# A change to a kernel

A Trainium2 kernel in Tile for eight cores. Each change is traced through the code before it is run; then its result is given, and at the end why.

## The reference

~~~python
import numpy as np
import jax
import jax.numpy as jnp
def _softmax(x, axis=-1):
    return jax.nn.softmax(x, axis=axis)
def _gelu(x):
    return jax.nn.gelu(x, approximate=True)
def _silu(x):
    return jax.nn.silu(x)
def _sigmoid(x):
    return jax.nn.sigmoid(x)
def _layernorm(x, axis=-1, eps=1e-05):
    m = jnp.mean(x, axis=axis, keepdims=True)
    v = jnp.var(x, axis=axis, keepdims=True)
    return (x - m) / jnp.sqrt(v + eps)
def _scatter_add(tgt, idx, src, axis=0):
    return tgt.at[idx].add(src)
def _segment_sum(src, seg, n):
    return jax.ops.segment_sum(src, seg, n)
kernel_name = 'mk_xattn_ffn_d1_seqx_r8_9e84fe'
def setup_float32(seed: int=0):
    np.random.seed(seed)
    _w = jnp.asarray
    def _rec_inputs():
        import jax
        import jax.numpy as jnp
        _rk = jax.random.key(0)
        x = -0.0003929 + 0.9999 * jax.random.normal(jax.random.fold_in(_rk, 1), (4, 256, 256), jnp.float32)
        _lenS = 256 - jax.random.randint(jax.random.fold_in(_rk, 7), (4,), 0, max(1, 256 // 4) + 1, jnp.int32)
        _lenS2 = 256 - jax.random.randint(jax.random.fold_in(_rk, 8), (4,), 0, max(1, 256 // 4) + 1, jnp.int32)
        _ctx_1024P = jax.random.normal(jax.random.fold_in(_rk, 11), (4, 16, 128), jnp.float32)
        _ctx_1024c = jax.random.dirichlet(jax.random.fold_in(_rk, 511), 0.3 * jnp.ones((16,), jnp.float32), (4, 256))
        _ctx_1024t = jnp.einsum('bsk,bkd->bsd', _ctx_1024c, _ctx_1024P)
        _ctx_1024t = _ctx_1024t * jax.lax.rsqrt(jnp.mean(jnp.square(_ctx_1024t)) + 1e-12) * 0.953939
        ctx_1024 = 0.000227908 + 0.99994 * (_ctx_1024t + 0.3 * jax.random.normal(jax.random.fold_in(_rk, 611), (4, 256, 128), jnp.float32))
        return (x, ctx_1024)
    x, ctx_1024 = _rec_inputs()
    def _L0_xattn_setup():
        import jax, jax.numpy as jnp
        import numpy as np
        EPS = 1e-05
        def rmsnorm(x, g, eps=EPS):
            var = jnp.mean(jnp.square(x), axis=-1, keepdims=True)
            return x * jax.lax.rsqrt(var + eps) * g
        key = jax.random.key(0)
        ks = jax.random.split(key, 8)
        B, Sq, Skv = (2, 512, 64)
        dim, cdim, H, D = (256, 128, 16, 128)
        inner = H * D
        s = lambda f: 1.0 / np.sqrt(f)
        return {'hidden_states': jax.random.normal(ks[0], (B, Sq, dim), jnp.float32), 'encoder_hidden_states': jax.random.normal(ks[1], (B, Skv, cdim), jnp.float32), 'Wq': jax.random.normal(ks[2], (dim, inner), jnp.float32) * s(dim), 'Wk': jax.random.normal(ks[3], (cdim, inner), jnp.float32) * s(cdim), 'Wv': jax.random.normal(ks[4], (cdim, inner), jnp.float32) * s(cdim), 'Wo': jax.random.normal(ks[5], (inner, dim), jnp.float32) * s(inner), 'gq': jnp.ones((D,), jnp.float32), 'gk': jnp.ones((D,), jnp.float32)}
    _L0_xattn_all = _L0_xattn_setup()
    _L0_xattn_in = {k: v for k, v in _L0_xattn_all.items() if k in ('Wq', 'Wk', 'Wv', 'Wo', 'gq', 'gk')}
    del _L0_xattn_all
    def _L0_ffn_setup():
        import jax, jax.numpy as jnp
        import numpy as np
        DIM = 256
        HIDDEN = 1024
        GROUP = 64
        def _ternary_weight(w, group_size):
            wb = w.astype(jnp.bfloat16)
            wg = wb.reshape(-1, group_size)
            scale = jnp.clip(jnp.mean(jnp.abs(wg), axis=-1, keepdims=True), 1e-08, None)
            q = jnp.clip(jnp.round(wg / scale), -1.0, 1.0)
            qs = (q * scale).reshape(w.shape).astype(w.dtype)
            return w + jax.lax.stop_gradient(qs - w)
        def _rms_norm(x):
            eps = jnp.asarray(jnp.finfo(x.dtype).eps, x.dtype)
            ms = jnp.mean(jnp.square(x), axis=-1, keepdims=True)
            return x * jax.lax.rsqrt(ms + eps)
        key = jax.random.key(0)
        k_x, k_fc, k_proj = jax.random.split(key, 3)
        x = jax.random.normal(k_x, (4, 512, DIM), dtype=jnp.float32)
        W_fc = jax.random.normal(k_fc, (HIDDEN, DIM), dtype=jnp.float32) / np.sqrt(DIM)
        W_proj = jax.random.normal(k_proj, (DIM, HIDDEN), dtype=jnp.float32) / np.sqrt(HIDDEN)
        return {'x': x, 'W_fc': W_fc, 'W_proj': W_proj}
    _L0_ffn_all = _L0_ffn_setup()
    _L0_ffn_in = {k: v for k, v in _L0_ffn_all.items() if k in ('W_fc', 'W_proj')}
    del _L0_ffn_all
    return {'x': x, 'ctx_1024': ctx_1024, 'L0_xattn_Wq': _L0_xattn_in['Wq'], 'L0_xattn_Wk': _L0_xattn_in['Wk'], 'L0_xattn_Wv': _L0_xattn_in['Wv'], 'L0_xattn_Wo': _L0_xattn_in['Wo'], 'L0_xattn_gq': _L0_xattn_in['gq'], 'L0_xattn_gk': _L0_xattn_in['gk'], 'L0_ffn_W_fc': _L0_ffn_in['W_fc'], 'L0_ffn_W_proj': _L0_ffn_in['W_proj']}
def reference_float32(x, ctx_1024, L0_xattn_Wq, L0_xattn_Wk, L0_xattn_Wv, L0_xattn_Wo, L0_xattn_gq, L0_xattn_gk, L0_ffn_W_fc, L0_ffn_W_proj):
    import jax
    import jax.numpy as jnp
    def _L0_xattn_ref(hidden_states, encoder_hidden_states, Wq, Wk, Wv, Wo, gq, gk):
        import jax, jax.numpy as jnp
        import numpy as np
        EPS = 1e-05
        def rmsnorm(x, g, eps=EPS):
            var = jnp.mean(jnp.square(x), axis=-1, keepdims=True)
            return x * jax.lax.rsqrt(var + eps) * g
        B, Sq, _ = hidden_states.shape
        Skv = encoder_hidden_states.shape[1]
        D = gq.shape[0]
        H = Wq.shape[1] // D
        scale = 1.0 / np.sqrt(D)
        q = (hidden_states @ Wq).reshape(B, Sq, H, D)
        k = (encoder_hidden_states @ Wk).reshape(B, Skv, H, D)
        v = (encoder_hidden_states @ Wv).reshape(B, Skv, H, D)
        q = rmsnorm(q, gq)
        k = rmsnorm(k, gk)
        scores = jnp.einsum('bqhd,bkhd->bhqk', q, k) * scale
        attn = jax.nn.softmax(scores, axis=-1)
        out = jnp.einsum('bhqk,bkhd->bqhd', attn, v)
        out = out.reshape(B, Sq, H * D)
        return out @ Wo
    def _L0_ffn_ref(x, W_fc, W_proj):
        import jax, jax.numpy as jnp
        import numpy as np
        DIM = 256
        HIDDEN = 1024
        GROUP = 64
        def _ternary_weight(w, group_size):
            wb = w.astype(jnp.bfloat16)
            wg = wb.reshape(-1, group_size)
            scale = jnp.clip(jnp.mean(jnp.abs(wg), axis=-1, keepdims=True), 1e-08, None)
            q = jnp.clip(jnp.round(wg / scale), -1.0, 1.0)
            qs = (q * scale).reshape(w.shape).astype(w.dtype)
            return w + jax.lax.stop_gradient(qs - w)
        def _rms_norm(x):
            eps = jnp.asarray(jnp.finfo(x.dtype).eps, x.dtype)
            ms = jnp.mean(jnp.square(x), axis=-1, keepdims=True)
            return x * jax.lax.rsqrt(ms + eps)
        w1 = _ternary_weight(W_fc, GROUP)
        h = jnp.einsum('bsd,hd->bsh', x, w1)
        h = jnp.square(jax.nn.relu(h))
        hn = _rms_norm(h)
        w2 = _ternary_weight(W_proj, GROUP)
        return jnp.einsum('bsh,dh->bsd', hn, w2)
    x = x + _L0_xattn_ref(_layernorm(x, axis=-1), ctx_1024, L0_xattn_Wq, L0_xattn_Wk, L0_xattn_Wv, L0_xattn_Wo, L0_xattn_gq, L0_xattn_gk)
    x = x + _L0_ffn_ref(_layernorm(x, axis=-1), L0_ffn_W_fc, L0_ffn_W_proj)
    return x
_drawn_inputs = setup_float32
def setup_float32(seed=0):
    import zlib
    import numpy as np
    out = dict(_drawn_inputs(seed))
    spreads = {'L0_xattn_gq': (1.0, 0.2), 'L0_xattn_gk': (1.0, 0.2)}
    factors = {}
    for name, (base, spread) in spreads.items():
        noise = np.random.default_rng([zlib.crc32(name.encode()), seed]).standard_normal(out[name].shape)
        drawn = base * np.exp(spread * noise) if base else spread * noise
        out[name] = jnp.asarray(drawn.astype(out[name].dtype))
    for name, factor in factors.items():
        out[name] = (out[name] * factor).astype(out[name].dtype)
    return out
def setup_inputs():
    return {k: jnp.asarray(v).astype(jnp.bfloat16) for k, v in setup_float32(0).items()}
def reference(**inputs):
    out = reference_float32(**{k: v.astype(jnp.float32) for k, v in inputs.items()})
    return jax.tree.map(lambda v: v.astype(jnp.bfloat16), out)
~~~

## The kernel

This version passes the check below.

~~~python
import numpy as np
import concourse.bass as bass
import concourse.tile as tile
from concourse import mybir
from concourse.libnrt import (
    PhysicalAddress,
    get_dma_mask_from_physical,
    logical_to_physical_core_id,
)
F32 = mybir.dt.float32
BF16 = mybir.dt.bfloat16
ACT = mybir.ActivationFunctionType
OP = mybir.AluOpType
AX = mybir.AxisListType
ET = mybir.EngineType
ALL = ("core_a", "core_b", "hbm")
BATCH = ("core_a", "core_b")
GROUP = [list(range(8))]
P = 128
def input_shard_spec():
    return {
        "x": (BATCH, None, None),
        "ctx_1024": (BATCH, None, None),
        "L0_xattn_Wq": (None, "hbm"),
        "L0_xattn_Wk": (None, "hbm"),
        "L0_xattn_Wv": (None, "hbm"),
        "L0_xattn_Wo": ("hbm", None),
        "L0_ffn_W_fc": (ALL, None),
        "L0_ffn_W_proj": (None, ALL),
    }
def _peer(arm, rank):
    lg = arm.logical - arm.logical % 8 + rank
    phys = logical_to_physical_core_id(lg, arm.node_id_4, trn_type="TRN2")
    pa = PhysicalAddress.from_phys(phys)
    return pa, get_dma_mask_from_physical(arm.pa.phys, phys)
def _weight_sends(arm, cc, wg):
    rank = arm.logical % 8
    taken, sends = 0, []
    for q in sorted((q for q in range(8) if q != rank), key=lambda q: (q // 4 == rank // 4)):
        pa, mask = _peer(arm, q)
        free = [e for e in range(16) if (mask & ~taken) >> e & 1][:2]
        engines = sum(1 << e for e in free)
        assert len(free) == 2
        taken |= engines
        sends.append(bass.RemoteDMATransfer(
            dma_engine_mask=engines, src=wg[:, 0, :],
            dst=bass.Dst(wg[:, rank ^ q, :], rid=pa.rid, pnc=pa.pnc, write_sem=cc.sems[0].sem)))
    return sends
def _inc_to_rank0(rank):
    return 0 if rank == 0 else 16 if rank < 4 else 8
def kernel(tc, ins, outs):
    nc = tc.nc
    x, ctx = ins["x"], ins["ctx_1024"]
    Wq, Wk, Wv, Wo = (ins["L0_xattn_" + k] for k in ("Wq", "Wk", "Wv", "Wo"))
    gq, gk = ins["L0_xattn_gq"], ins["L0_xattn_gk"]
    Wfc, Wproj = ins["L0_ffn_W_fc"], ins["L0_ffn_W_proj"]
    out = outs[0]
    V, S, T, G = nc.vector, nc.scalar, nc.tensor, nc.gpsimd
    from contextlib import ExitStack
    with ExitStack() as es:
        sb = es.enter_context(tc.sbuf_pool(name="sb", bufs=1))
        pp = es.enter_context(tc.psum_pool(name="pp", bufs=8))
        def bank(name, shape, dt=F32):
            return pp.tile(shape, dt, name=name, tag="b")
        def st(name, shape, dt=BF16):
            return sb.tile(shape, dt, name=name)
        x_sb = st("x_sb", [P, 2, 256])
        c_sb = st("c_sb", [P, 2, 128])
        wq_sb = st("wq_sb", [P, 2, 1024])
        wk_sb = st("wk_sb", [P, 1024])
        wv_sb = st("wv_sb", [P, 1024])
        wo_sb = st("wo_sb", [P, 8, 256])
        wf_sb = st("wf_sb", [P, 512])
        g_sb = st("g_sb", [P, 2])
        wg = st("wg", [P, 8, 512])
        wmine = st("wmine", [P, 512])
        recv = st("recv", [P, 256])
        part = st("part", [P, 256])
        gat = st("gat", [P, 8, 256])
        es.enter_context(tc.manual_schedule(
            engines={ET.PE, ET.Activation, ET.DVE, ET.Pool, ET.SP}))
        nc.sync.dma_start(out=c_sb[:], in_=ctx[0].rearrange("(c p) d -> p c d", p=P))
        S.dma_start(out=x_sb[:], in_=x[0].rearrange("(t p) d -> p t d", p=P))
        nc.sync.dma_start(out=wk_sb[:], in_=Wk[:, :])
        wqv = Wq.rearrange("(c p) n -> p c n", p=P)
        for g in range(2):
            nc.sync.dma_start(out=wq_sb[:, :, g * 512:(g + 1) * 512],
                              in_=wqv[:, :, g * 512:(g + 1) * 512])
        S.preload_act_table_set("natural_log_exp_and_others")
        ident = st("ident", [P, P])
        ones = st("ones", [P, P])
        selw = st("selw", [P, 240])
        back = st("back", [P, 8, P])
        epsk = st("epsk", [P, 1], F32)
        epsq = st("epsq", [P, 1], F32)
        G.memset(ones[:], 1.0)
        G.affine_select(out=ident[:], in_=ones[:], pattern=[[-1, P]], compare_op=OP.is_equal,
                        fill=0.0, base=0, channel_multiplier=1)
        G.dma_start(out=g_sb[:, 0:1], in_=gq.rearrange("(p o) -> p o", o=1))
        G.dma_start(out=g_sb[:, 1:2], in_=gk.rearrange("(p o) -> p o", o=1))
        nc.sync.dma_start(out=wf_sb[:, 0:256], in_=Wfc[:, :])
        nc.sync.dma_start(out=wf_sb[:, 256:512].rearrange("p (t h) -> p t h", t=2),
                          in_=Wproj.rearrange("(t p) h -> p t h", p=P))
        nc.sync.dma_start(out=wv_sb[:], in_=Wv[:, :])
        nc.sync.dma_start(out=wo_sb[:], in_=Wo.rearrange("(h p) n -> p h n", p=P))
        G.affine_select(out=back[:], in_=ones[:].unsqueeze(1).broadcast_to([P, 8, P]),
                        pattern=[[-16, 8], [0, P]], compare_op=OP.is_equal,
                        fill=0.0, base=0, channel_multiplier=1)
        v_sb = st("v_sb", [P, 2, 8, 129])
        G.memset(v_sb[:, :, :, 128:129], 1.0)
        warm = st("warm", [P, 512])
        V.memset(warm[:], 0.0)
        V.memset(selw[:], 0.0)
        V.memset(selw[:, 112:128], 1.0)
        V.memset(epsk[:], 1e-5)
        V.memset(epsq[:], 65536.0 * 128 * 1e-10)
        half = nc.vector.partition_id() % 2
        cT = st("cT", [P, 256])
        pw = bank("pw", [P, 512])
        def spin(n):
            for _ in range(n):
                T.matmul(pw[:], warm[:, 0:P], warm[:], start=True, stop=True)
        spin(5)
        ps = bank("ps_c", [P, 256], BF16)
        for c in range(2):
            T.transpose(ps[:, c * P:(c + 1) * P], c_sb[:, c, :], ident[:])
        V.tensor_copy(cT[:], ps[:])
        spin(2)
        xsum = st("xsum", [P, 2], F32)
        xj = st("xj", [P, 2, 256])
        xn = st("xn", [P, 2, 256])
        for t in range(2):
            S.activation(xj[:, t, :], x_sb[:, t, :], ACT.Copy, accum_out=xsum[:, t:t + 1])
        for t in range(2):
            slot = 1 - half if t == 0 else half
            V.tensor_scalar(xn[:, bass.ds(slot, 1), :], x_sb[:, t:t + 1, :], 256.0, xsum[:, t:t + 1],
                            OP.mult, OP.subtract)
        xT = st("xT", [P, 2, 2, P])
        sqx = st("sqx", [P, 2, 2, P])
        kraw = st("kraw", [P, 8, 256])
        sqk = st("sqk", [P, 8, 256])
        kT = st("kT", [P, 8, 256])
        pbs = st("pbs", [P, 8, 256])
        qraw = st("qraw", [P, 2, 8, P])
        sqq = st("sqq", [P, 2, 8, P])
        qT = st("qT", [P, 2, 8, P])
        gg = st("gg", [P, 1], F32)
        rk = st("rk", [P, 256], F32)
        rkb = st("rkb", [P, 256])
        rq = st("rq", [P, 2, P], F32)
        rqb = st("rqb", [P, 2, P])
        pT = st("pT", [P, 2, 8, 2, P])
        on = st("on", [P, 2, 8, P])
        oT = st("oT", [P, 2, 8, P])
        rc = st("rc", [P, 2, 8], F32)
        HG = [(0, 3), (3, 6), (6, 8)]
        tl = {}
        def sel(h):
            return selw[:, 112 - 16 * h:240 - 16 * h]
        def x_tr(t, evac=True):
            psx = tl["psx", t] = bank("psx", [P, 2, P], BF16)
            for c in range(2):
                T.transpose(psx[:, c, :], xn[:, t, c * P:(c + 1) * P], ident[:])
            if evac:
                x_ev(t)
        def x_ev(t):
            V.tensor_copy(xT[:, t], tl["psx", t][:])
        def x_sq(t):
            G.tensor_scalar(sqx[:, t], xT[:, t], 0.5e-5, None, OP.mult)
            G.tensor_tensor(sqx[:, t], sqx[:, t], xT[:, t], OP.mult)
        def k_mm(j):
            pk = tl["pk", j] = bank("pk", [P, 2, 256])
            for i in range(2):
                h = 2 * j + i
                T.matmul(pk[:, i, :], wk_sb[:, h * P:(h + 1) * P], cT[:], start=True, stop=True)
        def k_raw(j):
            hs = slice(2 * j, 2 * j + 2)
            S.copy(kraw[:, hs, :], tl["pk", j][:])
        def k_sq(j):
            hs = slice(2 * j, 2 * j + 2)
            V.tensor_tensor(sqk[:, hs, :], kraw[:, hs, :], kraw[:, hs, :], OP.mult)
        def k_sel(j):
            if j == 0:
                tl["psk2"] = bank("psk2", [P, 256])
            for h in (2 * j, 2 * j + 1):
                T.matmul(tl["psk2"][:], sel(h), sqk[:, h, :], start=h == 0, stop=h == 7)
        def k_rs():
            S.activation(rk[:], tl["psk2"][:], ACT.Ln, bias=epsk[:], scale=1.0 / 128)
            S.activation(rkb[:], rk[:], ACT.Exp, scale=-0.5)
        def k_back(j):
            pb = tl["pbk", j] = bank("pbk", [P, 2, 256])
            for i in range(2):
                T.matmul(pb[:, i, :], back[:, 2 * j + i, :], rkb[:], start=True, stop=True)
        def k_scale(j):
            hs = slice(2 * j, 2 * j + 2)
            V.scalar_tensor_tensor(kT[:, hs, :], tl["pbk", j][:], gg[:], kraw[:, hs, :],
                                   OP.mult, OP.mult)
        def k_pbs(j):
            hs = slice(2 * j, 2 * j + 2)
            S.activation(pbs[:, hs, :], tl["pbk", j][:], ACT.Copy, scale=gg[:])
        def k_scale_s(j):
            hs = slice(2 * j, 2 * j + 2)
            V.tensor_tensor(kT[:, hs, :], pbs[:, hs, :], kraw[:, hs, :], OP.mult)
        def q_mm(t, g):
            pq = tl["pq", t, g] = bank("pq", [P, 4, P])
            for j in range(4):
                h = 4 * g + j
                for c in range(2):
                    T.matmul(pq[:, j, :], wq_sb[:, c, h * P:(h + 1) * P], xT[:, t, c, :],
                             start=c == 0, stop=c == 1)
        def q_raw(t, g):
            S.copy(qraw[:, t, 4 * g:4 * g + 4, :], tl["pq", t, g][:])
        def q_sq(t, g, eng):
            gs = slice(4 * g, 4 * g + 4)
            eng.tensor_tensor(sqq[:, t, gs, :], qraw[:, t, gs, :], qraw[:, t, gs, :], OP.mult)
        def q_sel(t, g):
            if g == 0:
                tl["psq2", t] = bank("psq2", [P, P])
                for c in range(2):
                    T.matmul(tl["psq2", t][:], ones[:], sqx[:, t, c, :], start=c == 0, stop=False)
            for h in range(4 * g, 4 * g + 4):
                T.matmul(tl["psq2", t][:], sel(h), sqq[:, t, h, :], start=False, stop=h == 7)
        def q_rs(t):
            S.activation(rq[:, t], tl["psq2", t][:], ACT.Ln, bias=epsq[:])
            S.activation(rqb[:, t], rq[:, t], ACT.Exp, scale=-0.5)
        def q_back(t, g):
            pb = tl["pbq", t, g] = bank("pbq", [P, 4, P])
            for j in range(4):
                T.matmul(pb[:, j, :], back[:, 4 * g + j, :], rqb[:, t], start=True, stop=True)
        def q_scale(t, g):
            gs = slice(4 * g, 4 * g + 4)
            V.tensor_tensor(qT[:, t, gs, :], tl["pbq", t, g][:], qraw[:, t, gs, :], OP.mult)
        def v_mm(c, s):
            pv = tl["pv", c, s] = bank("pv", [P, 4, P])
            T.matmul(pv[:], cT[:, c * P:(c + 1) * P], wv_sb[:, s * 512:(s + 1) * 512],
                     start=True, stop=True)
        def v_ev(c, s, eng):
            dst = v_sb[:, c, 4 * s:4 * s + 4, 0:128]
            if eng is S:
                S.copy(dst, tl["pv", c, s][:])
            else:
                V.tensor_copy(dst, tl["pv", c, s][:])
        def s_mm(t, j):
            pS = tl["pS", t, j] = bank("pS", [P, 2, 2, P])
            for i in range(2):
                h = 2 * j + i
                for c in range(2):
                    T.matmul(pS[:, i, c, :], kT[:, h, c * P:(c + 1) * P], qT[:, t, h, :],
                             start=True, stop=True)
        def s_exp(t, j):
            S.activation(pT[:, t, 2 * j:2 * j + 2], tl["pS", t, j][:], ACT.Exp)
        pe = st("pe", [P, 256])
        nmx = st("nmx", [P, 1], F32)
        def flag():
            G.tensor_tensor(gab[:], g_sb[:, 0:1], g_sb[:, 1:2], OP.mult)
            G.tensor_tensor(gab[:], gab[:], gab[:], OP.mult)
            G.tensor_reduce(gmx[:], gab[:], AX.C, OP.max)
            G.tensor_scalar(gflag[:], gmx[:], 25.0, None, OP.is_gt)
        def true_max(t):
            for h in range(8):
                sn = bank("sn", [P, 256])
                T.matmul(sn[:], qT[:, t, h, :], kT[:, h, :], start=True, stop=True)
                V.tensor_reduce(nmx[:], sn[:], AX.X, OP.max)
                V.tensor_scalar(nmx[:], nmx[:], -1.0, None, OP.mult)
                S.activation(pe[:], sn[:], ACT.Exp, bias=nmx[:])
                pn = bank("pn", [P, 2, P], BF16)
                for c in range(2):
                    T.transpose(pn[:, c, :], pe[:, c * P:(c + 1) * P], ident[:])
                V.tensor_copy(pT[:, t, h], pn[:])
        def guard():
            with tc.If(unsafe != 0):
                true_max(0)
                true_max(1)
                for k in range(3):
                    av(0, k)
                    o_norm(0, k)
                    o_tr(0, k)
                    o_ev(0, k, V)
                    wo(0, k)
                S.copy(part[:], tl["po", 0][:])
        def av(t, k):
            a, b = HG[k]
            pa = tl["pa", t, k] = bank("pa", [P, b - a, 129])
            for h in range(a, b):
                for c in range(2):
                    T.matmul(pa[:, h - a, :], pT[:, t, h, c, :], v_sb[:, c, h, :],
                             start=c == 0, stop=c == 1)
        def o_norm(t, k):
            a, b = HG[k]
            pa = tl["pa", t, k]
            V.reciprocal(rc[:, t, a:b], pa[:, :, 128])
            V.tensor_tensor(on[:, t, a:b, :], pa[:, :, 0:128],
                            rc[:, t, a:b].unsqueeze(2).broadcast_to([P, b - a, P]), OP.mult)
        def o_tr(t, k):
            a, b = HG[k]
            pt = tl["pt", t, k] = bank("pt", [P, b - a, P], BF16)
            for h in range(a, b):
                T.transpose(pt[:, h - a, :], on[:, t, h, :], ident[:])
        def o_ev(t, k, eng):
            a, b = HG[k]
            if eng is S:
                S.copy(oT[:, t, a:b, :], tl["pt", t, k][:])
            else:
                V.tensor_copy(oT[:, t, a:b, :], tl["pt", t, k][:])
        def wo(t, k):
            if k == 0:
                tl["po", t] = bank("po", [P, 256])
            a, b = HG[k]
            for h in range(a, b):
                T.matmul(tl["po", t][:], oT[:, t, h, :], wo_sb[:, h, :], start=h == 0, stop=h == 7)
        w3 = wf_sb[:].rearrange("p (g e) -> p g e", e=64)
        sc = st("sc", [P, 8], F32)
        scb = st("scb", [P, 8])
        thr = st("thr", [P, 8], F32)
        wu = st("wu", [P, 2, 8, 64], F32)
        wp = st("wp", [P, 2, 8, 64])
        wn = st("wn", [P, 8, 64])
        wt = st("wt", [P, 8, 64])
        wtf = wt[:].rearrange("p g e -> p (g e)")
        bc8 = [P, 8, 64]
        def w_scale():
            V.tensor_reduce(sc[:], w3, AX.X, OP.add, apply_absolute_value=True)
        def w_quant():
            G.tensor_scalar(scb[:], sc[:], 1.0 / 64, 1e-8, OP.mult, OP.max)
            G.tensor_scalar(thr[:], scb[:], 0.501953125, None, OP.mult)
            G.tensor_tensor(wu[:, 0], w3, thr[:].unsqueeze(2).broadcast_to(bc8), OP.subtract)
            G.tensor_tensor(wu[:, 1], w3, thr[:].unsqueeze(2).broadcast_to(bc8), OP.add)
            G.tensor_scalar(wp[:, 0], wu[:, 0], 0.0, None, OP.is_gt)
            G.tensor_scalar(wp[:, 1], wu[:, 1], 0.0, None, OP.is_lt)
            G.tensor_tensor(wn[:], wp[:, 0], wp[:, 1], OP.subtract)
            G.tensor_tensor(wt[:], wn[:], scb[:].unsqueeze(2).broadcast_to(bc8), OP.mult)
        def w_tr():
            psw = tl["psw"] = bank("psw", [P, 512], BF16)
            for i in range(4):
                T.transpose(psw[:, i * P:(i + 1) * P], wtf[:, i * P:(i + 1) * P], ident[:])
        gab = st("gab", [P, 1], F32)
        gmx = st("gmx", [1, 1], F32)
        gflag = st("gflag", [1, 1], mybir.dt.int32)
        G.memset(gat[:], 0.0)
        cc = es.enter_context(tc.collective(
            replica_groups=GROUP, shared_outs=[wg[:], recv[:], gat[:]], sems=3))
        k_mm(0)
        k_mm(1)
        x_tr(0)
        x_sq(0)
        x_tr(1, False)
        k_mm(2)
        k_mm(3)
        k_raw(0)
        k_raw(1)
        k_sq(0)
        x_ev(1)
        x_sq(1)
        flag()
        q_mm(0, 0)
        q_mm(0, 1)
        V.tensor_tensor(gg[:], g_sb[:, 0:1], g_sb[:, 1:2], OP.mult)
        k_raw(2)
        k_sq(1)
        k_sel(0)
        k_raw(3)
        k_sq(2)
        k_sel(1)
        q_raw(0, 0)
        k_sq(3)
        k_sel(2)
        k_sel(3)
        q_raw(0, 1)
        k_rs()
        q_sq(0, 0, V)
        w_scale()
        w_quant()
        q_sq(0, 1, V)
        q_sel(0, 0)
        v_mm(0, 0)
        v_mm(1, 0)
        v_ev(0, 0, S)
        v_ev(1, 0, S)
        q_mm(1, 0)
        k_back(0)
        k_back(1)
        k_scale(0)
        k_pbs(1)
        q_sel(0, 1)
        q_rs(0)
        k_back(2)
        k_back(3)
        k_scale_s(1)
        k_scale(2)
        unsafe = nc.values_load(gflag[:], engines=[ET.PE, ET.Activation, ET.DVE],
                                min_val=0, max_val=1)
        q_mm(1, 1)
        q_back(0, 0)
        q_back(0, 1)
        q_scale(0, 0)
        k_pbs(3)
        q_raw(1, 0)
        q_raw(1, 1)
        s_mm(0, 0)
        s_exp(0, 0)
        s_mm(0, 1)
        s_exp(0, 1)
        k_scale_s(3)
        q_sq(1, 0, V)
        q_scale(0, 1)
        q_sel(1, 0)
        s_mm(0, 2)
        s_mm(0, 3)
        s_exp(0, 2)
        q_sq(1, 1, V)
        q_sel(1, 1)
        q_rs(1)
        s_exp(0, 3)
        v_mm(0, 1)
        v_mm(1, 1)
        v_ev(0, 1, S)
        v_ev(1, 1, S)
        av(0, 0)
        o_norm(0, 0)
        q_back(1, 0)
        q_back(1, 1)
        q_scale(1, 0)
        s_mm(1, 0)
        s_exp(1, 0)
        s_mm(1, 1)
        s_exp(1, 1)
        q_scale(1, 1)
        av(0, 1)
        o_norm(0, 1)
        av(0, 2)
        s_mm(1, 2)
        s_exp(1, 2)
        o_norm(0, 2)
        s_mm(1, 3)
        s_exp(1, 3)
        w_tr()
        o_tr(0, 0)
        o_ev(0, 0, V)
        o_tr(0, 1)
        o_ev(0, 1, V)
        S.copy(wmine[:], tl["psw"][:])
        o_tr(0, 2)
        o_ev(0, 2, V)
        wo(0, 0)
        wo(0, 1)
        wo(0, 2)
        S.copy(part[:], tl["po", 0][:])
        inc = cc.remote_dma_broadcast_einops(
            wg[:], wmine[:], remote_sem=cc.sems[0], repeat="R p f -> S p R f")
        guard()
        for arm in tc.SwitchCoreId([ET.Pool], n=256):
            pa_, mask = _peer(arm, (arm.logical % 8) ^ 1)
            cc.remote_dma(recv[:], part[:], remote_sem=cc.sems[1], pid=pa_.pnc,
                          routing_id=pa_.rid, dma_engine_mask=mask)
        cc.wait_inc(cc.sems[1], 16, acquire=[recv[:]])
        av(1, 0)
        o_norm(1, 0)
        av(1, 1)
        o_norm(1, 1)
        o_tr(1, 0)
        o_ev(1, 0, S)
        av(1, 2)
        o_norm(1, 2)
        o_tr(1, 1)
        o_ev(1, 1, S)
        wo(1, 0)
        o_tr(1, 2)
        o_ev(1, 2, V)
        wo(1, 1)
        wo(1, 2)
        xr = st("xr", [P, 1, 256], F32)
        V.tensor_tensor(xr[:], x_sb[:, bass.ds(half, 1), :], recv[:].unsqueeze(1), OP.add)
        po1 = tl["po", 1]
        xr = st("xr", [P, 1, 256], F32)
        V.tensor_tensor(xr[:], x_sb[:, bass.ds(half, 1), :], recv[:].unsqueeze(1), OP.add)
        x2 = st("x2", [P, 256], F32)
        x2s = st("x2s", [P, 1], F32)
        V.tensor_tensor_reduce(x2[:], po1[:], xr[:, 0, :], 1.0, 0.0, OP.add, OP.add, x2s[:])
        xn2 = st("xn2", [P, 256])
        xT2 = st("xT2", [P, 2, P])
        V.tensor_scalar(xn2[:], x2[:], 256.0, x2s[:], OP.mult, OP.subtract)
        psx2 = bank("psx2", [P, 2, P], BF16)
        for c in range(2):
            T.transpose(psx2[:, c, :], xn2[:, c * P:(c + 1) * P], ident[:])
        V.tensor_copy(xT2[:], psx2[:])
        cc.wait_inc(cc.sems[0], inc, acquire=[wg[:]])
        st2 = st("st2", [P, 6], F32)
        mv2 = st("mv2", [P, 2], F32)
        be = st("be", [P, 1], F32)
        rl = st("rl", [P, 8, P])
        h2 = st("h2", [P, 8, P])
        ph = [None] * 4
        def f1(k):
            ph[k] = bank("ph", [P, 2, P])
            for i in range(2):
                for c in range(2):
                    T.matmul(ph[k][:, i, :], wg[:, 2 * k + i, c * P:(c + 1) * P], xT2[:, c, :],
                             start=c == 0, stop=c == 1)
            ks = slice(2 * k, 2 * k + 2)
            S.activation(rl[:, ks, :], ph[k][:], ACT.Relu, scale=1.0 / 256)
            V.tensor_tensor(h2[:, ks, :], rl[:, ks, :], rl[:, ks, :], OP.mult)
        py = bank("py", [P, 256])
        pg = bank("pg", [P, P])
        def f2(k):
            for r in (2 * k, 2 * k + 1):
                T.matmul(py[:], h2[:, r, :], wg[:, r, 256:512], start=r == 0, stop=r == 7)
        def gram(k):
            for r in (2 * k, 2 * k + 1):
                T.matmul(pg[:], h2[:, r, :], h2[:, r, :], start=r == 0, stop=r == 7)
        f1(0)
        V.bn_stats(st2[:], x2[:])
        V.bn_aggr(mv2[:], st2[:])
        V.tensor_scalar(be[:], mv2[:, 1:2], 1e-5, None, OP.add)
        V.scalar_tensor_tensor(be[:], be[:], float(np.finfo(np.float32).eps), be[:],
                               OP.mult, OP.mult)
        f1(1)
        gram(0)
        f1(2)
        gram(1)
        f1(3)
        f2(0)
        gram(2)
        f2(1)
        gram(3)
        f2(2)
        f2(3)
        dg = st("dg", [P, P], F32)
        ss = st("ss", [P, 1], F32)
        rf = st("rf", [P, 1], F32)
        V.tensor_tensor_reduce(dg[:], pg[:], ident[:], 1.0, 0.0, OP.mult, OP.add, ss[:])
        S.activation(rf[:], ss[:], ACT.Ln, bias=be[:], scale=1.0 / 1024)
        S.activation(rf[:], rf[:], ACT.Exp, scale=-0.5)
        V.scalar_tensor_tensor(gat[:, 0, :], py[:], rf[:], x2[:], OP.mult, OP.add)
        for arm in tc.SwitchCoreId([ET.Pool], n=256):
            rank = arm.logical % 8
            if rank == 0:
                cc.wait_inc(cc.sems[2], sum(map(_inc_to_rank0, range(8))), acquire=[gat[:]])
            else:
                pa_, mask = _peer(arm, 0)
                assert bin(mask).count("1") == _inc_to_rank0(rank)
                cc.remote_dma(gat[:, rank, :], gat[:, 0, :], remote_sem=cc.sems[2], pid=pa_.pnc,
                              routing_id=pa_.rid, dma_engine_mask=mask)
        ov = out[:, :, :].flatten().rearrange("(r p d) -> p r d", p=P, d=256)
        nc.sync.dma_start(out=ov[:, 0:4, :], in_=gat[:, 0:4, :])
        S.dma_start(out=ov[:, 4:8, :], in_=gat[:, 4:8, :])
~~~

## The check

Each version is built for the chip and then run in the instruction-level simulator with its race detector on. The run must end, and the outputs must be finite and agree with the reference within bounds. A version can fail by a data race, a semaphore race, a deadlock, NaN or inf, wrong values, a read of memory that it has not written, or a refusal by the build. The simulator fills memory that was never written with NaN and refuses most reads of bytes that still belong to an earlier tile. Tile gives a tile its slot at its first write; tiles of one tag take their slots in the order in which the code first writes them, while other ready work may be reordered; a deadlock over slots is found when the kernel is built.

## Change 1, to the kernel above

~~~diff
--- before.py
+++ after.py
@@ -15,6 +15,7 @@
 ET = mybir.EngineType
 ALL = ("core_a", "core_b", "hbm")
 BATCH = ("core_a", "core_b")
+MAGIC = 1.5 * 2.0 ** 23
 GROUP = [list(range(8))]
 P = 128
 def input_shard_spec():
@@ -81,6 +82,8 @@
             engines={ET.PE, ET.Activation, ET.DVE, ET.Pool, ET.SP}))
         nc.sync.dma_start(out=c_sb[:], in_=ctx[0].rearrange("(c p) d -> p c d", p=P))
         S.dma_start(out=x_sb[:], in_=x[0].rearrange("(t p) d -> p t d", p=P))
+        S.dma_start(out=g_sb[:, 0:1], in_=gq.rearrange("(p o) -> p o", o=1))
+        S.dma_start(out=g_sb[:, 1:2], in_=gk.rearrange("(p o) -> p o", o=1))
         nc.sync.dma_start(out=wk_sb[:], in_=Wk[:, :])
         wqv = Wq.rearrange("(c p) n -> p c n", p=P)
         for g in range(2):
@@ -96,8 +99,6 @@
         G.memset(ones[:], 1.0)
         G.affine_select(out=ident[:], in_=ones[:], pattern=[[-1, P]], compare_op=OP.is_equal,
                         fill=0.0, base=0, channel_multiplier=1)
-        G.dma_start(out=g_sb[:, 0:1], in_=gq.rearrange("(p o) -> p o", o=1))
-        G.dma_start(out=g_sb[:, 1:2], in_=gk.rearrange("(p o) -> p o", o=1))
         nc.sync.dma_start(out=wf_sb[:, 0:256], in_=Wfc[:, :])
         nc.sync.dma_start(out=wf_sb[:, 256:512].rearrange("p (t h) -> p t h", t=2),
                           in_=Wproj.rearrange("(t p) h -> p t h", p=P))
@@ -114,6 +115,7 @@
         V.memset(selw[:, 112:128], 1.0)
         V.memset(epsk[:], 1e-5)
         V.memset(epsq[:], 65536.0 * 128 * 1e-10)
+        V.memset(gat[:], 0.0)
         half = nc.vector.partition_id() % 2
         cT = st("cT", [P, 256])
         pw = bank("pw", [P, 512])
@@ -216,10 +218,11 @@
         def q_sel(t, g):
             if g == 0:
                 tl["psq2", t] = bank("psq2", [P, P])
+            for h in range(4 * g, 4 * g + 4):
+                T.matmul(tl["psq2", t][:], sel(h), sqq[:, t, h, :], start=h == 0, stop=False)
+            if g == 1:
                 for c in range(2):
-                    T.matmul(tl["psq2", t][:], ones[:], sqx[:, t, c, :], start=c == 0, stop=False)
-            for h in range(4 * g, 4 * g + 4):
-                T.matmul(tl["psq2", t][:], sel(h), sqq[:, t, h, :], start=False, stop=h == 7)
+                    T.matmul(tl["psq2", t][:], ones[:], sqx[:, t, c, :], start=False, stop=c == 1)
         def q_rs(t):
             S.activation(rq[:, t], tl["psq2", t][:], ACT.Ln, bias=epsq[:])
             S.activation(rqb[:, t], rq[:, t], ACT.Exp, scale=-0.5)
@@ -267,17 +270,12 @@
                 for c in range(2):
                     T.transpose(pn[:, c, :], pe[:, c * P:(c + 1) * P], ident[:])
                 V.tensor_copy(pT[:, t, h], pn[:])
-        def guard():
+        def guard(redo):
             with tc.If(unsafe != 0):
                 true_max(0)
                 true_max(1)
-                for k in range(3):
-                    av(0, k)
-                    o_norm(0, k)
-                    o_tr(0, k)
-                    o_ev(0, k, V)
-                    wo(0, k)
-                S.copy(part[:], tl["po", 0][:])
+                for step in redo:
+                    step()
         def av(t, k):
             a, b = HG[k]
             pa = tl["pa", t, k] = bank("pa", [P, b - a, 129])
@@ -303,40 +301,45 @@
             else:
                 V.tensor_copy(oT[:, t, a:b, :], tl["pt", t, k][:])
         def wo(t, k):
-            if k == 0:
+            if k == 0 and t == 0:
                 tl["po", t] = bank("po", [P, 256])
             a, b = HG[k]
             for h in range(a, b):
-                T.matmul(tl["po", t][:], oT[:, t, h, :], wo_sb[:, h, :], start=h == 0, stop=h == 7)
+                T.matmul(tl["po", t][:], oT[:, t, h, :], wo_sb[:, h, :],
+                         start=t == 0 and h == 0, stop=h == 7)
         w3 = wf_sb[:].rearrange("p (g e) -> p g e", e=64)
         sc = st("sc", [P, 8], F32)
         scb = st("scb", [P, 8])
-        thr = st("thr", [P, 8], F32)
-        wu = st("wu", [P, 2, 8, 64], F32)
-        wp = st("wp", [P, 2, 8, 64])
-        wn = st("wn", [P, 8, 64])
+        rsc = st("rsc", [P, 8], F32)
+        wr = st("wr", [P, 8, 64])
         wt = st("wt", [P, 8, 64])
         wtf = wt[:].rearrange("p g e -> p (g e)")
         bc8 = [P, 8, 64]
         def w_scale():
             V.tensor_reduce(sc[:], w3, AX.X, OP.add, apply_absolute_value=True)
-        def w_quant():
-            G.tensor_scalar(scb[:], sc[:], 1.0 / 64, 1e-8, OP.mult, OP.max)
-            G.tensor_scalar(thr[:], scb[:], 0.501953125, None, OP.mult)
-            G.tensor_tensor(wu[:, 0], w3, thr[:].unsqueeze(2).broadcast_to(bc8), OP.subtract)
-            G.tensor_tensor(wu[:, 1], w3, thr[:].unsqueeze(2).broadcast_to(bc8), OP.add)
-            G.tensor_scalar(wp[:, 0], wu[:, 0], 0.0, None, OP.is_gt)
-            G.tensor_scalar(wp[:, 1], wu[:, 1], 0.0, None, OP.is_lt)
-            G.tensor_tensor(wn[:], wp[:, 0], wp[:, 1], OP.subtract)
-            G.tensor_tensor(wt[:], wn[:], scb[:].unsqueeze(2).broadcast_to(bc8), OP.mult)
+            V.tensor_scalar(scb[:], sc[:], 1.0 / 64, 1e-8, OP.mult, OP.max)
+            V.reciprocal(rsc[:], scb[:])
+        def w_ratio():
+            G.tensor_tensor(wr[:], w3, rsc[:].unsqueeze(2).broadcast_to(bc8), OP.mult)
+        def w_round():
+            V.tensor_scalar(wr[:], wr[:], MAGIC, MAGIC, OP.add, OP.subtract)
+            V.tensor_scalar(wr[:], wr[:], 1.0, -1.0, OP.min, OP.max)
+        def w_mul():
+            G.tensor_tensor(wt[:], wr[:], scb[:].unsqueeze(2).broadcast_to(bc8), OP.mult)
         def w_tr():
             psw = tl["psw"] = bank("psw", [P, 512], BF16)
             for i in range(4):
                 T.transpose(psw[:, i * P:(i + 1) * P], wtf[:, i * P:(i + 1) * P], ident[:])
+        xo = st("xo", [P, 256])
+        def x_own():
+            V.tensor_copy(xo[:].unsqueeze(1), x_sb[:, bass.ds(half, 1), :])
+        def wo_x():
+            tl["po", 1] = bank("po", [P, 256])
+            T.matmul(tl["po", 1][:], ident[:], xo[:], start=True, stop=False)
         gab = st("gab", [P, 1], F32)
         gmx = st("gmx", [1, 1], F32)
         gflag = st("gflag", [1, 1], mybir.dt.int32)
-        G.memset(gat[:], 0.0)
+        flag()
         cc = es.enter_context(tc.collective(
             replica_groups=GROUP, shared_outs=[wg[:], recv[:], gat[:]], sems=3))
         k_mm(0)
@@ -351,7 +354,6 @@
         k_sq(0)
         x_ev(1)
         x_sq(1)
-        flag()
         q_mm(0, 0)
         q_mm(0, 1)
         V.tensor_tensor(gg[:], g_sb[:, 0:1], g_sb[:, 1:2], OP.mult)
@@ -361,98 +363,113 @@
         k_raw(3)
         k_sq(2)
         k_sel(1)
+        unsafe = nc.values_load(gflag[:], engines=[ET.PE, ET.Activation, ET.DVE],
+                                min_val=0, max_val=1)
         q_raw(0, 0)
         k_sq(3)
         k_sel(2)
         k_sel(3)
         q_raw(0, 1)
         k_rs()
+        w_scale()
+        w_ratio()
         q_sq(0, 0, V)
-        w_scale()
-        w_quant()
         q_sq(0, 1, V)
         q_sel(0, 0)
+        q_sel(0, 1)
+        q_rs(0)
+        q_mm(1, 0)
+        k_back(0)
+        k_back(1)
+        q_back(0, 0)
+        k_scale(0)
+        k_pbs(1)
+        q_scale(0, 0)
+        k_back(2)
+        q_back(0, 1)
+        k_back(3)
+        s_mm(0, 0)
+        k_pbs(2)
+        q_raw(1, 0)
+        k_scale_s(1)
+        q_scale(0, 1)
+        w_round()
+        w_mul()
+        q_mm(1, 1)
+        s_exp(0, 0)
+        s_mm(0, 1)
+        k_pbs(3)
+        k_scale_s(2)
+        q_raw(1, 1)
+        q_sq(1, 0, V)
+        k_scale_s(3)
+        s_exp(0, 1)
+        s_mm(0, 2)
+        s_mm(0, 3)
+        q_sq(1, 1, V)
+        q_sel(1, 0)
+        q_sel(1, 1)
+        s_exp(0, 2)
+        q_rs(1)
+        s_exp(0, 3)
         v_mm(0, 0)
         v_mm(1, 0)
         v_ev(0, 0, S)
         v_ev(1, 0, S)
-        q_mm(1, 0)
-        k_back(0)
-        k_back(1)
-        k_scale(0)
-        k_pbs(1)
-        q_sel(0, 1)
-        q_rs(0)
-        k_back(2)
-        k_back(3)
-        k_scale_s(1)
-        k_scale(2)
-        unsafe = nc.values_load(gflag[:], engines=[ET.PE, ET.Activation, ET.DVE],
-                                min_val=0, max_val=1)
-        q_mm(1, 1)
-        q_back(0, 0)
-        q_back(0, 1)
-        q_scale(0, 0)
-        k_pbs(3)
-        q_raw(1, 0)
-        q_raw(1, 1)
-        s_mm(0, 0)
-        s_exp(0, 0)
-        s_mm(0, 1)
-        s_exp(0, 1)
-        k_scale_s(3)
-        q_sq(1, 0, V)
-        q_scale(0, 1)
-        q_sel(1, 0)
-        s_mm(0, 2)
-        s_mm(0, 3)
-        s_exp(0, 2)
-        q_sq(1, 1, V)
-        q_sel(1, 1)
-        q_rs(1)
-        s_exp(0, 3)
+        q_back(1, 0)
+        q_back(1, 1)
+        av(0, 0)
         v_mm(0, 1)
         v_mm(1, 1)
         v_ev(0, 1, S)
         v_ev(1, 1, S)
-        av(0, 0)
-        o_norm(0, 0)
-        q_back(1, 0)
-        q_back(1, 1)
         q_scale(1, 0)
         s_mm(1, 0)
+        o_norm(0, 0)
+        q_scale(1, 1)
         s_exp(1, 0)
         s_mm(1, 1)
         s_exp(1, 1)
-        q_scale(1, 1)
         av(0, 1)
-        o_norm(0, 1)
         av(0, 2)
         s_mm(1, 2)
         s_exp(1, 2)
-        o_norm(0, 2)
         s_mm(1, 3)
         s_exp(1, 3)
+        o_norm(0, 1)
+        o_norm(0, 2)
+        x_own()
         w_tr()
+        S.copy(wmine[:], tl["psw"][:])
+        inc = cc.remote_dma_broadcast_einops(
+            wg[:], wmine[:], remote_sem=cc.sems[0], repeat="R p f -> S p R f")
+        def redo_av(k):
+            def f():
+                av(0, k)
+                o_norm(0, k)
+            return f
+        def redo_tr(k):
+            def f():
+                o_tr(0, k)
+                o_ev(0, k, V)
+            return f
+        guard([redo_av(0), redo_av(1), redo_av(2)])
         o_tr(0, 0)
         o_ev(0, 0, V)
         o_tr(0, 1)
         o_ev(0, 1, V)
-        S.copy(wmine[:], tl["psw"][:])
         o_tr(0, 2)
-        o_ev(0, 2, V)
+        o_ev(0, 2, S)
         wo(0, 0)
         wo(0, 1)
         wo(0, 2)
         S.copy(part[:], tl["po", 0][:])
-        inc = cc.remote_dma_broadcast_einops(
-            wg[:], wmine[:], remote_sem=cc.sems[0], repeat="R p f -> S p R f")
-        guard()
         for arm in tc.SwitchCoreId([ET.Pool], n=256):
             pa_, mask = _peer(arm, (arm.logical % 8) ^ 1)
             cc.remote_dma(recv[:], part[:], remote_sem=cc.sems[1], pid=pa_.pnc,
                           routing_id=pa_.rid, dma_engine_mask=mask)
         cc.wait_inc(cc.sems[1], 16, acquire=[recv[:]])
+        wo_x()
         av(1, 0)
         o_norm(1, 0)
         av(1, 1)
@@ -468,25 +485,21 @@
         o_ev(1, 2, V)
         wo(1, 1)
         wo(1, 2)
-        xr = st("xr", [P, 1, 256], F32)
-        V.tensor_tensor(xr[:], x_sb[:, bass.ds(half, 1), :], recv[:].unsqueeze(1), OP.add)
-        po1 = tl["po", 1]
-        xr = st("xr", [P, 1, 256], F32)
-        V.tensor_tensor(xr[:], x_sb[:, bass.ds(half, 1), :], recv[:].unsqueeze(1), OP.add)
         x2 = st("x2", [P, 256], F32)
         x2s = st("x2s", [P, 1], F32)
-        V.tensor_tensor_reduce(x2[:], po1[:], xr[:, 0, :], 1.0, 0.0, OP.add, OP.add, x2s[:])
+        V.tensor_tensor_reduce(x2[:], tl["po", 1][:], recv[:], 1.0, 0.0, OP.add, OP.add, x2s[:])
         xn2 = st("xn2", [P, 256])
         xT2 = st("xT2", [P, 2, P])
+        st2 = st("st2", [P, 6], F32)
+        mv2 = st("mv2", [P, 2], F32)
+        be = st("be", [P, 1], F32)
         V.tensor_scalar(xn2[:], x2[:], 256.0, x2s[:], OP.mult, OP.subtract)
         psx2 = bank("psx2", [P, 2, P], BF16)
         for c in range(2):
             T.transpose(psx2[:, c, :], xn2[:, c * P:(c + 1) * P], ident[:])
+        V.bn_stats(st2[:], x2[:])
         V.tensor_copy(xT2[:], psx2[:])
         cc.wait_inc(cc.sems[0], inc, acquire=[wg[:]])
-        st2 = st("st2", [P, 6], F32)
-        mv2 = st("mv2", [P, 2], F32)
-        be = st("be", [P, 1], F32)
         rl = st("rl", [P, 8, P])
         h2 = st("h2", [P, 8, P])
         ph = [None] * 4
@@ -496,31 +509,42 @@
                 for c in range(2):
                     T.matmul(ph[k][:, i, :], wg[:, 2 * k + i, c * P:(c + 1) * P], xT2[:, c, :],
                              start=c == 0, stop=c == 1)
+        def relu(k):
             ks = slice(2 * k, 2 * k + 2)
-            S.activation(rl[:, ks, :], ph[k][:], ACT.Relu, scale=1.0 / 256)
+            S.activation(rl[:, ks, :], ph[k][:], ACT.Relu)
+        def relu_sq(k):
+            ks = slice(2 * k, 2 * k + 2)
             V.tensor_tensor(h2[:, ks, :], rl[:, ks, :], rl[:, ks, :], OP.mult)
-        py = bank("py", [P, 256])
-        pg = bank("pg", [P, P])
+        def relu_v(k):
+            ks = slice(2 * k, 2 * k + 2)
+            V.tensor_scalar(rl[:, ks, :], ph[k][:], 0.0, None, OP.max)
         def f2(k):
             for r in (2 * k, 2 * k + 1):
                 T.matmul(py[:], h2[:, r, :], wg[:, r, 256:512], start=r == 0, stop=r == 7)
         def gram(k):
             for r in (2 * k, 2 * k + 1):
                 T.matmul(pg[:], h2[:, r, :], h2[:, r, :], start=r == 0, stop=r == 7)
-        f1(0)
-        V.bn_stats(st2[:], x2[:])
+        for k in range(4):
+            f1(k)
+        py = bank("py", [P, 256])
+        pg = bank("pg", [P, P])
+        relu(0)
+        relu_v(1)
+        relu_sq(0)
+        relu_sq(1)
+        relu(2)
+        relu_sq(2)
+        relu(3)
+        relu_sq(3)
         V.bn_aggr(mv2[:], st2[:])
         V.tensor_scalar(be[:], mv2[:, 1:2], 1e-5, None, OP.add)
-        V.scalar_tensor_tensor(be[:], be[:], float(np.finfo(np.float32).eps), be[:],
+        V.scalar_tensor_tensor(be[:], be[:], float(np.finfo(np.float32).eps) / 65536.0, be[:],
                                OP.mult, OP.mult)
-        f1(1)
         gram(0)
-        f1(2)
+        f2(0)
         gram(1)
-        f1(3)
-        f2(0)
+        f2(1)
         gram(2)
-        f2(1)
         gram(3)
         f2(2)
         f2(3)
@@ -528,7 +552,7 @@
         ss = st("ss", [P, 1], F32)
         rf = st("rf", [P, 1], F32)
         V.tensor_tensor_reduce(dg[:], pg[:], ident[:], 1.0, 0.0, OP.mult, OP.add, ss[:])
-        S.activation(rf[:], ss[:], ACT.Ln, bias=be[:], scale=1.0 / 1024)
+        S.activation(rf[:], ss[:], ACT.Ln, bias=be[:], scale=1.0 / (1024 * 65536.0))
         S.activation(rf[:], rf[:], ACT.Exp, scale=-0.5)
         V.scalar_tensor_tensor(gat[:, 0, :], py[:], rf[:], x2[:], OP.mult, OP.add)
         for arm in tc.SwitchCoreId([ET.Pool], n=256):
~~~

### Trace

1. The diff in order.
 - `MAGIC` is a new constant, 12582912.
 - The `g_sb` loads move from the Pool queue to the Activation queue.
 - `gat` is cleared by VectorE instead of Pool.
 - `q_sel` puts the `sqx` matmuls last in group `psq2`.
 - `guard(redo)` now takes a list of steps.
 - `wo` opens a bank only for t=0. `wo_x` opens `po` for t=1 with `ident` and the new `xo`.
 - Weight quantisation uses `rsc`, `wr` and rounding by `MAGIC`.
 - `flag()` and `values_load` move earlier.
 - The attention schedule is reordered over the 8 slots of tag "b".
 - The guard moves ahead of `o_tr(0, 0)`.
 - `xr` goes; `x2` is formed from `po` and `recv`.
 - `f1` loses its ReLU. `relu`, `relu_v` and `relu_sq` are new, without the 1/256.
 - `be` and the scale of `rf` gain a factor 1/65536.

2. `g_sb` and `flag()`. Both columns are loaded on the Activation queue before `flag()` reads them, and `gab`, `gmx` and `gflag` are created just above the call. `values_load` follows later in the code. Tile sets the DMA and Pool waits, so `gflag` is written before it is read.

3. `gat`. Can the local clear hit a peer's remote write into rank 0? The clear precedes `w_round` on VectorE. That feeds `w_mul`, `w_tr`, `wmine` and the broadcast. A peer waits `cc.wait_inc(cc.sems[0], inc, ...)` before `f1`, and sends `gat` only after that. VectorE is strict FIFO, and the chain runs through completion waits from `w_round` on. Closed; the other seven slots still hold zeros on ranks other than 0.

4. `q_sel`. For t=0, g=0, h=0 the matmul has `start=h == 0` and writes all 128 partitions by 128 columns, since `sel(0)` is 128 wide. h=1..7 accumulate with start False. Then c=0 and c=1 add `ones` times `sqx`, with stop at c=1. Both groups are called for each t before `q_rs(t)`. The sum is the same as before.

5. PSUM slots, counted as tiles with an access still to come.
 - After `k_mm(3)`: pk0, pk1, psx1, pk2, pk3, which is 5.
 - At `k_sel(0)`: pk3, pq00, pq01, psk2, which is 4.
 - After `k_rs`: 0.
 - After `q_back(0, 0)`: pq10, pbk0, pbk1, pbq00, which is 4.
 - At `s_mm(0, 0)`: pq10, pbk2, pbq01, pbk3, pS00, which is 5.
 - At `q_sel(1, 0)`: pS02, pS03, psq2, which is 3.
 - At `v_mm(1, 1)`: pbq10, pbq11, pa00, pv01, pv11, which is 5.
 - At the guard: 0.
 - In the FFN: ph0 to ph3, pg, py, which is 6.
 The count never reaches 8 and is 0 at the guard, so program order always frees a slot. `pg` is first written before `py`, by `gram(0)`, which is harmless at 6.

6. Attention reads. `s_mm(0, 0)` needs kT heads 0 and 1 (`k_scale(0)`) and qT group 0 (`q_scale(0, 0)`), both above it. `s_mm(0, 1)` has `k_scale_s(1)` above it. `s_mm(0, 2)` and `s_mm(0, 3)` have `k_scale_s(2)`, `k_scale_s(3)` and `q_scale(0, 1)` above them. `av(0, 0)` takes heads 0 to 2, covered by `v_ev(0, 0, S)` and `v_ev(1, 0, S)`; `av(0, 1)` starts at head 3 and follows the other two evacuations. Every read has its writer above it.

7. Guard. If taken, `pT` is rebuilt for both t, then `av(0, k)` and `o_norm(0, k)` rewrite `on` before `o_tr(0, 0)`. `part` is formed once, afterwards. t=1 has not run `av` yet. Nothing stale remains.

8. Residual. `wo_x` writes `ident.T @ xo` with start True over the whole [128, 256], and `wo(1, k)` accumulates with start False. The sum with `recv` is x plus both partial products, the old `xr` sum. VectorE reads one PSUM input and one SBUF input there, so the Trainium skill's page on PSUM (at most one tensor input from PSUM) is met.

9. Quantisation. `wr` is bf16 w/scale. Adding then subtracting `MAGIC` rounds to an integer half to even, inside one instruction; the Trainium skill's VectorE page gives fp32 internal compute. A ratio must round to bf16 above 0.5 to become 1, which matches the old 0.501953125 threshold up to rare ties. The clip gives -1, 0 or 1, and `wt` is that times `scb`. The scale of the weights is unchanged.

10. FFN scale, with u = w1·(x−m). `xn2` is 256·x2 minus the sum of 256 values, which is 256·(x−m). So `ph` is 256·u. The old `scale=1.0 / 256` returned it to u, and h2 was relu(u)². Now `relu` and `relu_v` both keep 256·relu(u), so h2 is 65536·relu(u)². Then `py` is 65536 times its old value.

11. Does `rf` compensate? Let m4 be the mean over 1024 hidden units of relu(u)⁴. `pg` is the product of h2 with itself, so its diagonal `ss` is 65536²·1024·m4. To undo 65536 in `py`, `rf` must be 1/(65536·sqrt(m4 + eps·std⁴)), which needs an argument of 65536²·(m4 + eps·std⁴) or an equal rescaling after it.
 The code has `scale=1.0 / (1024 * 65536.0)`, so the Ln argument is 65536·m4 plus eps·std⁴/65536. Ln, then Exp with scale -0.5, gives 1/(256·sqrt(m4)). The product `py`·`rf` is therefore 65536/256 = 256 times the reference FFN output.

12. Is a factor 1/256 present elsewhere? `gat[:, 0, :]` is `py` times `rf` plus `x2`. `wg[:, r, 256:512]` is the same `wt` as before, by step 9. `tensor_tensor_reduce` uses scale 1.0 with `ident`. No other line scales. The `be` factor is also inconsistent, since eps should grow with the first term, but eps is about 1.2e-7 and that is negligible.

13. Does it overflow first? With |u| of a few units, 256·u is about 1000, h2 about 1e6, its square about 1e12, and `ss` below roughly 1e15. The Ln argument is around 65536 times a small number. All are finite in fp32 and bf16, so no NaN or inf is met.

14. Other FFN points. `relu_v(1)` reads ph1 on VectorE while ACT reads ph0 or ph2, which are other banks. `relu_sq` follows its writer for each k, and `gram(k)` and `f2(k)` follow all four. `bn_stats` reads the finished `x2`, and `bn_aggr` comes later. No race or unwritten read is seen here.

15. Weighing. The slot counts, the moved clear and the moved guard close. The fault left is certain on every schedule and every core: `rf` is 256 times too large for the unscaled ReLU, so the FFN term added to `x2` is 256 times the reference. Finite wrong values are forecast.

Verdict before the run: it gives wrong values (chance of passing: 4 in 100).

### Result

The version gave wrong values.

~~~text
AssertionError: relative error 1.292048e+02 > 2e-2
assert 129.20480238948312 < 0.02
~~~

## Trying a fix

Step 11 found it: `rf` leaves the FFN term 256 times too large, an excess consistent with the finite relative error of 129.2 against the 0.02 bound. Step 12 adds the wrongly scaled `be`. Both Ln terms need the factor 65536².

~~~diff
--- before.py
+++ after.py
@@ -539,5 +539,5 @@
         V.bn_aggr(mv2[:], st2[:])
         V.tensor_scalar(be[:], mv2[:, 1:2], 1e-5, None, OP.add)
-        V.scalar_tensor_tensor(be[:], be[:], float(np.finfo(np.float32).eps) / 65536.0, be[:],
+        V.scalar_tensor_tensor(be[:], be[:], float(np.finfo(np.float32).eps) * 65536.0 ** 2, be[:],
                                OP.mult, OP.mult)
         gram(0)
@@ -553,5 +553,5 @@
         rf = st("rf", [P, 1], F32)
         V.tensor_tensor_reduce(dg[:], pg[:], ident[:], 1.0, 0.0, OP.mult, OP.add, ss[:])
-        S.activation(rf[:], ss[:], ACT.Ln, bias=be[:], scale=1.0 / (1024 * 65536.0))
+        S.activation(rf[:], ss[:], ACT.Ln, bias=be[:], scale=1.0 / 1024)
         S.activation(rf[:], rf[:], ACT.Exp, scale=-0.5)
         V.scalar_tensor_tensor(gat[:, 0, :], py[:], rf[:], x2[:], OP.mult, OP.add)
~~~

The Ln argument becomes 65536² times (m4 + eps·std⁴), so `rf` carries exactly 1/65536 and cancels the factor in `py`; the unscaled ReLU stays. The argument is then around 1e9, its logarithm near 21 and `rf` near 1e-5, all ordinary fp32 values. No access, wait or slot changes. What remains is a smaller error, in the quantisation or elsewhere, that the factor 256 hid, which looks unlikely. Chance of passing: 90 in 100.

The patched version passed the check.

The passing run confirms that the two patched lines together give values within bounds; the patched version was not run on a chip. The patch cures the fault, adds no order and gives up nothing of the change: both ReLUs stay unscaled. Restoring 1/256 in `relu` and `relu_v`, with the old constants for `rf` and `be`, would serve too. The `be` line was not tested alone, so its need is not proven by the run.

## Why change 1 failed

The rule comes from the code: the factor that `py` carries must be cancelled by `rf`, so the argument of Ln must carry that factor squared, in the eps term as well. Before the change, `scale=1.0 / 256` in the ReLU kept the factor at 1 ahead of the squarings. This is plain code arithmetic, so a chip would compute the same wrong output.

The trace in hindsight. The forecast of the trace was right. Step 11 decided it, with "65536/256 = 256 times the reference"; step 10 set it up. The eps factor noted in step 12 is a real but negligible inconsistency, and the patched version corrects it.

One step is false. Step 5 says "In the FFN: ph0 to ph3, pg, py, which is 6". All of `relu(0)`, `relu_v(1)`, `relu(2)` and `relu(3)` stand before `gram(0)`, the first write of `pg`. By that step's own count the peak is 4 (ph0 to ph3), then 2. The conclusion that 8 is never reached stands.

The run of the patched version passed with the race detector on, so the race and unwritten-read doubts closed in the simulator. It is unlikely to have tested step 7: the guarded branch needs a product of `gq` and `gk` above 5 in size, which gains drawn as exp(0.2·noise) make very unlikely.

To carry over. When a change removes a scale ahead of a squaring and a normalisation, carry the factor through every power: 256 becomes 65536 in `h2` and `py` and 65536² in `ss`, and the argument of Ln must keep that last one, in its bias too, so that `rf` divides by the 65536 that `py` carries.
